# A change to a kernel

A Trainium2 kernel in raw Bass. Each change is traced through the code before it is run; then its result is given, and at the end why.

## The inputs

From the reference program:

~~~python
kernel_name = 'mk_decoder_postln_d1_seqx_r2_098e56'
~~~

The reference program's inputs, by name, type and shape:

~~~text
x: float32 [4, 1024, 512]
ctx_1024: float32 [4, 1024, 512]
mask_BxSxS2_ik1: int32 [4, 1024, 1024]
L0_attn_Wa: float32 [512, 16]
L0_attn_ba: float32 [16]
L0_attn_We: float32 [512, 16]
L0_attn_be: float32 [16]
L0_attn_Wi: float32 [512, 512]
L0_attn_Wo: float32 [512, 512]
L0_attn_Wv: float32 [512, 512]
L0_attn_Wout: float32 [512, 512]
L0_attn_chi: float32 [16]
L0_attn_beta_p: float32 [16]
L0_attn_iv_p: float32 [16]
L0_attn_ov_p: float32 [16]
L0_xattn_Wq: float32 [512, 512]
L0_xattn_bq: float32 [512]
L0_xattn_Wk: float32 [512, 512]
L0_xattn_bk: float32 [512]
L0_xattn_Wv: float32 [512, 512]
L0_xattn_bv: float32 [512]
L0_xattn_Wo: float32 [512, 512]
L0_xattn_bo: float32 [512]
L0_ffn_sim_matrix: float32 [512, 16]
L0_ffn_gates: float32 [16]
L0_ffn_q_proj: float32 [16, 512, 64]
L0_ffn_k_proj: float32 [16, 512, 64]
L0_ffn_v_proj: float32 [16, 512, 64]
L0_ffn_o_proj: float32 [16, 64, 512]
~~~

## The kernel

This version passes the check below. Parts that the changes do not touch are left out, as marked.

~~~python
import math
from contextlib import ExitStack
import concourse.bass as bass
from concourse import mybir
P = 128
B, S, D, H = 4, 1024, 512, 16
DH = D // H
KT = D // P
TT = S // P
CH = 512
NC_ = S // CH
HALF = TT // NC_
PAIRS = H // 2
VW = DH + 2
EPS = 1e-5
SCALE = DH ** -0.5
MASKED = -57344.0 * 16384.0
ABSENT = -1e8
STACK_DMAS = 6
SLOTS = 3
PRING = 4
ALU = mybir.AluOpType
ACT = mybir.ActivationFunctionType
AX = mybir.AxisListType
# ... lines 25 to 29 left out
def attention_steps(masked):
    smax = lambda p: [("smax", p, h, t, c) for h in range(2) for t in range(TT) for c in range(NC_)]
    steps = [("Q", g, c) for g in range(KT) for c in range(NC_)]
# ... lines 33 to 40 left out
    for n, step in enumerate(rest):
# ... lines 42 to 49 left out
    GAPS = 4
# ... lines 51 to 93 left out
def attention(nc, masked, io):
    steps = attention_steps(masked)
    uses = [s for s in steps if s[0] not in ("st", "pv")]
    PER = len(uses) // 2
# ... lines 98 to 100 left out
    with ctx:
# ... lines 102 to 104 left out
        ctx.enter_context(nc.sbuf_tensor(f"arena{int(masked)}", [P, size], mybir.dt.uint8))
        start = -(-base // 64) * 64
        wide = {F32: 4, F32R: 4, BF16: 2, FP8: 1, I32: 4}
        def sb(name, shape, dt=F32, at=None):
            n = wide[dt]
            for k in shape[1:]:
                n *= k
            if at is None:
                at = start + used[0]
                used[0] += -(-n // 64) * 64
                assert used[0] + 64 <= size, (name, used[0], size)
            t = nc.alloc_sbuf_tensor_at(f"{name}_{int(masked)}", shape, dt, offset=at)
            place[name] = at
            return t
        place = {}
        sem = lambda n: ctx.enter_context(nc.semaphore(f"{n}_{int(masked)}"))
# ... lines 121 to 134 left out
        eye = sb("eye", [P, P])
# ... lines 136 to 155 left out
            ones = sb("ones", [P, 1])
# ... lines 157 to 172 left out
        psum = lambda n, shape: ctx.enter_context(nc.psum_tensor(f"{n}_{int(masked)}", shape, F32))
# ... lines 174 to 180 left out
        work_full = [sem(f"work_full{b}") for b in range(2)]
        work_free = [sem(f"work_free{b}") for b in range(2)]
        stage_full = [sem(f"stage_full{b}") for b in range(2)]
        stage_free = sem("stage_free")
# ... lines 185 to 229 left out
        NCH = len(chunks)
        upto = lambda what: max(n for n, c in enumerate(chunks) if c[0] == what) + 1
        def chunk_parts(what, k):
            if what in ("x", "x2"):
                return x_hi[:, k, :], x_lo[:, k, :]
            w = w1 if what in ("wq", "wv") else w0
            half = lambda part: w[:, part, 2 * k:2 * k + 2, :].rearrange("p k n -> p (k n)")
            return half(0), half(1)
        def wait_full(eng, i, step):
            n = use_no[step]
            eng.wait_ge(work_full[n % 2], i * PER + n // 2 + 1)
            return work[n % 2], work_free[n % 2]
        def alone(eng):
            eng.sem_inc(apart, 1)
        def chunks_of(what):
            return [n for n in range(NCH) if chunks[n][0] == what]
        SHARED = len([c for c in chunks if c[0] in shared])
        def nth_in_slot(n):
            return len([m for m in range(n + 1) if m % 2 == n % 2])
        def wait_place(eng, i, what):
            if what == "wq":
                eng.wait_ge(pv_done, 1 + i * PAIRS * TT)
            else:
                eng.wait_ge(proj_done, 1 + i * 4 + 1)
            eng.wait_ge(chunk_ready, i * NCH + chunks_of(what)[0])
# ... lines 255 to 317 left out
                def max_row(p):
                    sp.wait_ge(mrow_ready, i * PAIRS + p + 1)
                    alone(sp)
                    sp.dma_start(stack[3 * DH:3 * DH + 1, p % SLOTS, 0:2, :].bitcast(F32),
                                 mrow[:, :].bitcast(F32)).then_inc(mrow_in[p % SLOTS], 16)
# ... lines 323 to 343 left out
            def split(raw, hi, lo):
                pool.tensor_scalar(hi, raw, 1.0, 0.0, ALU.mult, ALU.add)
                pool.drain()
                return pool.tensor_tensor(lo, raw, hi.bitcast(F32), ALU.subtract)
# ... lines 348 to 435 left out
        def _(pe):
            pe.wait_ge(setup, 3)
            pe.wait_ge(const_in, 16 * (7 if masked else 27))
            with pe.Fori(0, B) as i:
                def parts(out, hi_l, lo_l, hi_r, lo_r):
                    for k in range(KT):
                        for n, (a, b) in enumerate(((hi_l, hi_r), (hi_l, lo_r), (lo_l, hi_r))):
                            last = pe.matmul(out, a(k), b(k), start=(k == 0 and n == 0),
                                             stop=(k == KT - 1 and n == 2))
                    return last
                def smax_ready(p):
                    s = p % SLOTS
                    pe.wait_ge(stacked[s], (i * len(pair_slots[s]) + pair_slots[s].index(p) + 1) * STACK_DMAS * 16)
                for step in steps:
# ... lines 450 to 493 left out
                    if kind in ("Q", "K"):
                        _, g, c = step
                        w = w1 if kind == "Q" else w0
                        if g == 0 and c == 0:
                            pe.wait_ge(chunk_ready, i * NCH + (upto("wq") if kind == "Q" else
                                                               before_group0))
                        last = parts(bank[:, :], lambda k: w[:, 0, k, g * P:(g + 1) * P],
# ... lines 501 to 503 left out
                    elif kind == "V":
                        t = step[1]
                        if t == 0:
                            pe.wait_ge(chunk_ready, i * NCH + upto("wv"))
                        last = parts(bank[:, :], lambda k: x_hi[:, k, t * P:(t + 1) * P],
                                     lambda k: x_lo[:, k, t * P:(t + 1) * P],
# ... lines 510 to 555 left out
                    elif kind == "RZ":
                        pe.wait_ge(vm_ready, i + 1)
                        pe.wait_ge(chunk_ready, i * NCH + upto("wo"))
                        last = parts(bank[:, :], lambda k: vm[:, 0, k, :], lambda k: vm[:, 1, k, :],
                                     lambda k: w0[:, 0, k, :], lambda k: w0[:, 1, k, :])
                    elif kind == "out":
                        t = step[1]
                        if t == 0:
                            pe.wait_ge(chunk_ready, i * NCH + upto("wo"))
                        pe.wait_ge(ct_split, 1 + i * TT + t + 1)
                        last = parts(bank[:, :], lambda k: qk[:, t % 4, k * P:(k + 1) * P],
# ... lines 567 to 574 left out
                    elif kind == "pad":
                        last = pe.matmul(bank[0:2 * TT, 0:P], mm[:, :], neg_eye[:, :], start=True, stop=True)
                    last.then_inc(work_full[n % 2], 1)
                    if step in (("Q", KT - 1, NC_ - 1), ("K", KT - 1, NC_ - 1), ("V", TT - 1), ("out", TT - 1)):
                        pe.drain().then_inc(proj_done, 1)
# ... lines 580 to 582 left out
        def _(act):
# ... lines 584 to 593 left out
            with act.Fori(0, B) as i:
                def split_hi(what):
                    wait_place(act, i, what)
                    alone(act)
                    for n in chunks_of(what):
                        act.wait_ge(stage_full[n % 2], (i * (NCH // 2) + nth_in_slot(n)) * 16)
                        act.activation(chunk_parts(*chunks[n])[0], stage[:, n % 2, :], ACT.Copy).then_inc(hi_split, 1)
                def load_mask_pieces(src, pieces):
                    for n in pieces:
                        t, c = n // NC_ % TT, n % NC_
                        act.wait_ge(mstage_free, 1 + i * 2 * NC_ * TT + max(n - 1, 0))
                        alone(act)
                        act.dma_start(mstage[:, n % 2, :],
                                      src[bass.ds(i, 1), t * P:(t + 1) * P, c * CH:(c + 1) * CH]
                                      .rearrange("b p s -> (b p) s")).then_inc(mstage_full[n % 2], 16)
                for step in steps:
# ... lines 610 to 614 left out
                    if kind in ("Q", "K"):
# ... lines 616 to 629 left out
                        else:
                            act.activation(dst, bank[:, :], ACT.Copy).then_inc(free, 1)
                    elif kind == "EX":
                        c = step[1]
# ... lines 634 to 636 left out
                    elif kind == "mneg":
                        bank, free = wait_full(act, i, step)
                        p = step[1]
                        if p > 0:
                            s = (p - 1) % SLOTS
                            act.wait_ge(mrow_in[s], (i * len(pair_slots[s]) + pair_slots[s].index(p - 1) + 1) * 16)
                        act.activation(mrow[:, :], bank[0:2 * TT, 0:P], ACT.Copy).then_inc(free, 1)
                        act.drain().then_inc(mrow_ready, 1)
                    elif kind == "apx":
                        bank, free = wait_full(act, i, step)
                        _, p, c = step
                        act.wait_ge(u_ready, 1 + (i * PAIRS + p) * NC_)
                        act.activation(apx[:, c, :], bank[:, :], ACT.Copy).then_inc(free, 1)
                        act.drain().then_inc(apx_ready, 1)
                    elif kind == "RZ":
                        bank, free = wait_full(act, i, step)
                        act.activation(rz[:, :], bank[:, :], ACT.Copy).then_inc(free, 1)
                        act.drain().then_inc(rz_ready, 1)
                    elif kind == "pad":
# ... lines 656 to 666 left out
                    elif kind == "xt":
                        t = step[1]
                        if t == 0:
                            for c in range(NC_):
                                half = slice(c * HALF, (c + 1) * HALF)
                                act.wait_ge(var_ready, i * NC_ + c + 1)
                                act.activation(sd[:, half], tmp[:, half], ACT.Sqrt).then_inc(sd_ready, 1)
                        if t == TT - 1:
                            act.wait_ge(x_ready, i * TT + TT)
# ... lines 676 to 679 left out
                        act.activation(xts[:, :, t * P:(t + 1) * P], bank[:, :].rearrange("p (k n) -> p k n", k=KT),
                                       ACT.Copy).then_inc(free, 1)
                        if t % HALF == HALF - 1:
                            c = t // HALF
# ... lines 684 to 691 left out
        def _(dve):
# ... lines 693 to 729 left out
            with dve.Fori(0, B) as i:
                def take_sums(p):
                    alone(dve)
                    dve.drain()
                    dve.wait_ge(pv_done, 1 + i * PAIRS * TT + (p + 1) * TT)
                    for c in range(NC_):
                        if masked:
                            dve.tensor_copy(u[:, c, :], acc[:, c, :]).then_inc(u_ready, 1)
                        else:
                            dve.wait_ge(apx_ready, (i * PAIRS + p) * NC_ + c + 1)
                            dve.tensor_tensor(u[:, c, :], acc[:, c, :], apx[:, c, :], ALU.mult).then_inc(u_ready, 1)
                def split_lo(what):
                    wait_place(dve, i, what)
                    alone(dve)
                    for j, n in enumerate(chunks_of(what)):
                        hi, lo = chunk_parts(*chunks[n])
                        dve.wait_ge(hi_split, i * SHARED + (len(chunks_of("wq")) if what == "x2" else 0) + j + 1)
                        alone(dve)
                        dve.tensor_tensor(lo, stage[:, n % 2, :], hi.bitcast(F32), ALU.subtract)\
                           .then_inc(stage_free, 1)
                        dve.drain().then_inc(chunk_ready, 1)
                def maxima(p):
                    if p > 0:
                        n = use_no[("mneg", p - 1)]
                        dve.wait_ge(work_full[n % 2], i * PER + n // 2 + 1)
                    alone(dve)
                    dve.drain()
# ... lines 757 to 766 left out
                for step in steps:
# ... lines 768 to 786 left out
                    if kind == "V":
# ... lines 788 to 790 left out
                        if masked:
                            dve.tensor_tensor(v_ext[:, t, :, 0:DH], val,
                                              bv[:, :].rearrange("p (h d) -> p h d", h=H), ALU.add).then_inc(free, 1)
                        else:
                            dve.tensor_tensor(v_ext[:, t, :, 0:DH], val,
                                              gate[:, t, :].unsqueeze(2).to_broadcast([P, H, DH]),
                                              ALU.mult).then_inc(free, 1)
                    elif kind == "EX":
                        bank, free = wait_full(dve, i, step)
                        c = step[1]
                        z = gate_t[0:2 * H, c * CH:(c + 1) * CH]
                        dve.tensor_scalar(z, bank[0:2 * H, :], bsm[:, 0:1], -87.0, ALU.add, ALU.max).then_inc(free, 1)
                        dve.drain().then_inc(gate_sum, 1)
                        dve.wait_ge(gate_exp, i * NC_ + c + 1)
# ... lines 805 to 815 left out
                    elif kind == "smax":
# ... lines 817 to 824 left out
                        else:
                            dve.tensor_reduce(mx[:, p % 2, j:j + 1], bank[:, :], AX.X, ALU.max).then_inc(free, 1)
                        if (h, t, c) == (1, TT - 1, NC_ - 1):
                            maxima(p)
# ... lines 829 to 862 left out
                    elif kind == "out":
                        t = step[1]
                        bank, free = wait_full(dve, i, step)
                        if t == 0:
                            dve.wait_ge(res_in, i * 16 + 16)
                        dve.tensor_tensor(y[:, t, :], bank[:, :], y[:, t, :], ALU.add).then_inc(free, 1)
                        dve.drain()
                        dve.bn_stats(stats[:, :], y[:, t, :])
# ... lines 871 to 873 left out
                        if t == HALF or t == TT - 1:
                            half = slice(c * HALF, (c + 1) * HALF)
                            dve.drain()
                            dve.tensor_scalar(tmp[:, half], mv[:, half, 1], EPS, None, ALU.add).then_inc(var_ready, 1)
                        if t in (HALF + 1, TT - 1):
                            dve.wait_ge(sd_ready, i * NC_ + c + 1)
# ... lines 880 to 887 left out
                            dve.tensor_scalar(sd[:, half], sd[:, half], -0.5, 1.5, ALU.mult, ALU.add)
                            dve.drain()
                            dve.tensor_tensor(rstd[:, half], rstd[:, half], sd[:, half], ALU.mult)
                            dve.drain()
                        if t > HALF:
                            ready = range((t - HALF - 1) * 2, (t - HALF) * 2) if t < TT - 1 else range(HALF, TT)
                            for q in ready:
                                dve.tensor_scalar(y[:, q, :], y[:, q, :], mv[:, q, 0:1], rstd[:, q:q + 1],
                                                  ALU.subtract, ALU.mult).then_inc(x_ready, 1)
E = 16
HD = 64
WIDE = E * HD
FK = WIDE // P
RING = 8
INV = HD ** -0.5
def ffn_steps():
    steps = [("SQ",), ("LT", 0), ("LT", 1), ("LG",)] + [("proj", w, t) for w in range(6) for t in range(TT)]
    steps += [("turn", n) for n in range(TT // 2)]
    halves = lambda qt: range(1 if qt < TT // 2 else 2)
    for n in range(TT + 2):
        if 2 <= n:
            steps += [("mixed_t", n - 2, g) for g in range(2)]
        if n < TT:
            steps += [("score", n, c) for c in halves(n)]
        if 1 <= n <= TT:
            steps += [("prob_t", n - 1, c) for c in halves(n - 1)]
        if 2 <= n:
            steps.append(("out", n - 2))
        if 1 <= n <= TT:
            steps.append(("pv", n - 1))
    while len(steps) % RING:
        steps.append(("pad", len(steps) % RING))
    return steps
def expert_layer(nc, io):
    steps = ffn_steps()
    PER = len(steps) // RING
    use_no = {s: n for n, s in enumerate(steps)}
    ctx = ExitStack()
    with ctx:
# ... lines 927 to 929 left out
        ctx.enter_context(nc.sbuf_tensor("arena_e", [P, size], mybir.dt.uint8))
        def sb(name, shape, dt=F32, at=None):
            n = 4
            for k in shape[1:]:
                n *= k
            if at is None:
                at = start + used[0]
                used[0] += -(-n // 64) * 64
                assert used[0] + 64 <= size, (name, used[0], size)
            place[name] = at
            return nc.alloc_sbuf_tensor_at(f"{name}_e", shape, dt, offset=at)
        place = {}
        sem = lambda n: ctx.enter_context(nc.semaphore(f"{n}_e"))
        w_in = sb("w_in", [P, 6, 2, KT, CH], F32R)
        w_out = sb("w_out", [P, 2, FK, D], F32R)
        x = sb("x", [P, 2, KT, S], F32R)
        prob = sb("prob", [P, 2, S], at=place["x"])
        mixed_t = sb("mixed_t", [P, 2, FK, P], F32R, at=place["x"] + 8 * S)
        prob_t = sb("prob_t", [P, TT, P])
        y = sb("y", [P, TT, D])
        w_stage = sb("w_stage", [P, 2, KT, CH], at=place["y"])
        weighted = sb("weighted", [P, 2, CH])
        mixed = sb("mixed", [P, E, HD], at=place["weighted"])
        lg_t = sb("lg_t", [E, S], at=place["weighted"])
        part = sb("part", [P, HD])
        qkv = sb("qkv", [P, 3, TT, HD])
        q_t = sb("q_t", [HD, S])
        k_t = sb("k_t", [HD, S])
        eye = sb("eye", [P, P])
        causal = sb("causal", [P, P])
        lower = sb("lower", [P, E, E])
        squares = sb("squares", [P, 2, S], at=place["q_t"])
        sim_raw = sb("sim_raw", [P, KT, E])
        sim_sq = sb("sim_sq", [P, KT, E])
        sim = sb("sim", [P, 2, KT, E], F32R)
        ones = sb("ones", [P, P])
        norm = sb("norm", [P, 4, E])
        gates = sb("gates", [P, E])
        lg = sb("lg", [P, TT, E])
        rw = sb("rw", [P, TT, E])
        pick = sb("pick", [P, TT, E])
        beats = sb("beats", [P, TT, E, E], at=place["q_t"])
        small = sb("small", [P, 10, TT])
        nmax = sb("nmax", [P, TT, 2])
# ... lines 974 to 979 left out
        rstd = sb("rstd", [P, TT])
        tmp = sb("tmp", [P, TT])
        bank_of = [ctx.enter_context(nc.psum_tensor(f"work{b}_e", [P, CH], F32)) for b in range(RING)]
        const_in = sem("const_in")
        setup = sem("setup")
        apart = sem("apart")
        norm_sem = sem("norm_sem")
        work_full = [sem(f"work_full{b}") for b in range(RING)]
        work_free = [sem(f"work_free{b}") for b in range(RING)]
        stage_full = [sem(f"stage_full{b}") for b in range(2)]
        stage_free = sem("stage_free")
        w_hi = sem("w_hi")
        w_ready = sem("w_ready")
        x_over = sem("x_over")
        x_raw = sem("x_raw")
        x_hi = sem("x_hi")
        squared = sem("squared")
        squares_used = sem("squares_used")
        scores_done = sem("scores_done")
        sums_in = sem("sums_in")
        lt_ready = sem("lt_ready")
        x_ready = sem("x_ready")
        proj_done = sem("proj_done")
        res_in = sem("res_in")
        roots = sem("roots")
        lg_ready = sem("lg_ready")
        exp_ready = sem("exp_ready")
        qkv_ready = sem("qkv_ready")
        turned_in = sem("turned_in")
        masked_in = sem("masked_in")
        prob_ready = sem("prob_ready")
        prob_t_ready = sem("prob_t_ready")
        mixed_ready = sem("mixed_ready")
        hi_ready = sem("hi_ready")
        lo_ready = sem("lo_ready")
        var_ready = sem("var_ready")
        sd_ready = sem("sd_ready")
        y_ready = sem("y_ready")
        stored = sem("stored")
        w_chunks = [w_in[:, w, :, :, :] for w in range(6)]
        w_chunks += [w_out[:, :, n * KT:(n + 1) * KT, :] for n in range(FK // KT)]
        NW = len(w_chunks)
        halves = lambda qt: range(1 if qt < TT // 2 else 2)
        keys = lambda qt, c: min(CH, (qt + 1) * P - c * CH)
        scored = lambda qt: sum(len(halves(q)) for q in range(qt + 1))
        SC = scored(TT - 1)
        def wait_full(eng, i, step):
            n = use_no[step]
            eng.wait_ge(work_full[n % RING], i * PER + n // RING + 1)
            return bank_of[n % RING], work_free[n % RING]
        def alone(eng):
            eng.sem_inc(apart, 1)
        block = ctx.enter_context(nc.Block("experts"))
        @block.sync
        def _(sp):
            for t, src in ((eye, io["eye"]), (causal, io["causal"])):
                sp.dma_start(t[:, :], src).then_inc(const_in, 16)
            sp.dma_start(lower[:, :, :], io["lower"].partition_broadcast(P)).then_inc(const_in, 16)
            sp.dma_start(gates[:, :], io["gates"].partition_broadcast(P)).then_inc(const_in, 16)
            sp.dma_start(sim_raw[:, :, :], io["sim"].rearrange("(k p) e -> p k e", p=P)).then_inc(const_in, 16)
            def load_x(i):
                sp.dma_start(x[:, 1, :, :].bitcast(F32), io["src_t"][bass.ds(i, 1), :, :]
                             .rearrange("b (k p) s -> p (b k) s", p=P)).then_inc(x_raw, 16)
            def load_res(i):
                sp.dma_start(y[:, :, :], io["res"][bass.ds(i, 1), :, :].rearrange("b (t p) d -> p (b t) d", p=P))\
                  .then_inc(res_in, 16)
            def store(i):
                sp.dma_start(io["out"][bass.ds(i, 1), :, :].rearrange("b (t p) d -> p (b t) d", p=P), y[:, :, :])\
                  .then_inc(stored, 16)
            for n in range(NW):
                if n == 1:
                    load_x(0)
                if n >= 2:
                    sp.wait_ge(stage_free, n - 1)
                if n < 6:
                    src = io[("wq", "wk", "wv")[n // 2]][:, (n % 2) * CH:(n % 2 + 1) * CH]
                else:
                    src = io["wo"][(n - 6) * D:(n - 5) * D, :]
                sp.dma_start(w_stage[:, n % 2, :, :], src.rearrange("(k p) n -> p k n", p=P))\
                  .then_inc(stage_full[n % 2], 16)
            sp.wait_ge(stage_free, NW)
            load_res(0)
            sp.wait_ge(setup, 3)
            with sp.Fori(0, B - 1) as i:
                sp.wait_ge(proj_done, i + 1)
                alone(sp)
                load_x(i + 1)
                sp.wait_ge(y_ready, i * TT + TT)
                alone(sp)
                store(i)
                sp.wait_ge(stored, 1 + (i + 1) * 16)
                alone(sp)
                load_res(i + 1)
            sp.wait_ge(y_ready, B * TT)
            store(B - 1)
            sp.wait_ge(stored, 1 + B * 16)
        @block.gpsimd
        def _(pool):
            for count in (*work_free, x_over, squares_used, scores_done, stored):
                pool.sem_inc(count, 1)
            pool.drain().then_inc(setup, 1)
            pool.wait_ge(setup, 3)
            with pool.Fori(0, B) as i:
                pool.wait_ge(scores_done, 1 + i)
                pool.wait_ge(x_raw, i * 16 + 16)
                alone(pool)
                for k in range(KT):
                    if k >= 2:
                        pool.wait_ge(squares_used, 1 + i * KT + k - 1)
                        alone(pool)
                    raw = x[:, 1, k, :].bitcast(F32)
                    pool.tensor_tensor(squares[:, k % 2, :], raw, raw, ALU.mult).then_inc(squared, 1)
        @block.tensor
        def _(pe):
# ... lines 1094 to 1099 left out
            with pe.Fori(0, B) as i:
                def parts(out, hi_l, lo_l, hi_r, lo_r, tiles=KT):
                    for k in range(tiles):
                        for n, (a, b) in enumerate(((hi_l, hi_r), (hi_l, lo_r), (lo_l, hi_r))):
                            last = pe.matmul(out, a(k), b(k), start=(k == 0 and n == 0),
                                             stop=(k == tiles - 1 and n == 2))
                    return last
                for n, step in enumerate(steps):
                    kind = step[0]
                    bank = bank_of[n % RING]
                    pe.wait_ge(work_free[n % RING], 1 + i * PER + n // RING)
                    if kind == "SQ":
                        for k in range(KT):
                            pe.wait_ge(squared, i * KT + k + 1)
                            alone(pe)
                            for t in range(TT):
                                last = pe.matmul(bank[:, k * TT + t:k * TT + t + 1], squares[:, k % 2, t * P:(t + 1) * P],
                                                 ones[:, 0:1], start=True, stop=True)
                            pe.drain().then_inc(squares_used, 1)
                    elif kind == "LT":
                        c = step[1]
                        pe.wait_ge(x_ready, (i + 1) * KT)
                        last = parts(bank[0:E, :], lambda k: sim[:, 0, k, :], lambda k: sim[:, 1, k, :],
                                     lambda k: x[:, 0, k, c * CH:(c + 1) * CH],
                                     lambda k: x[:, 1, k, c * CH:(c + 1) * CH])
                    elif kind == "LG":
                        pe.wait_ge(lt_ready, i + 1)
                        for t in range(TT):
                            last = pe.matmul(bank[:, t * E:(t + 1) * E], lg_t[:, t * P:(t + 1) * P], eye[0:E, 0:E],
                                             start=True, stop=True)
                    elif kind == "proj":
                        _, w, t = step
                        if t == 0:
                            pe.wait_ge(w_ready, w + 1)
                        last = parts(bank[:, :], lambda k: x[:, 0, k, t * P:(t + 1) * P],
                                     lambda k: x[:, 1, k, t * P:(t + 1) * P],
                                     lambda k: w_in[:, w, 0, k, :], lambda k: w_in[:, w, 1, k, :])
                    elif kind == "turn":
                        if step[1] == 0:
                            pe.wait_ge(qkv_ready, i + 1)
                        alone(pe)
                        for j in range(2):
                            for part_ in range(2):
# ... lines 1143 to 1150 left out
                    elif kind == "prob_t":
                        _, qt, c = step
                        pe.wait_ge(prob_ready, i * SC + scored(qt) - len(halves(qt)) + c + 1)
                        for j in range(keys(qt, c) // P):
                            last = pe.transpose(bank[:, j * P:(j + 1) * P],
# ... lines 1156 to 1169 left out
                    elif kind == "out":
                        qt = step[1]
                        pe.wait_ge(lo_ready, (i * TT + qt + 1) * 2)
                        if qt == 0:
                            pe.wait_ge(w_ready, NW)
                        last = parts(bank[:, :], lambda k: mixed_t[:, 0, k, :], lambda k: mixed_t[:, 1, k, :],
                                     lambda k: w_out[:, 0, k, :], lambda k: w_out[:, 1, k, :], FK)
                    elif kind == "pad":
                        last = pe.matmul(bank[:, 0:P], ones[:, :], eye[:, :], start=True, stop=True)
                    (pe.drain() if kind == "SQ" else last).then_inc(work_full[n % RING], 1)
                    if step == ("proj", 5, TT - 1):
                        pe.drain().then_inc(proj_done, 1)
                    if step == ("score", TT - 1, 1):
                        pe.drain().then_inc(scores_done, 1)
                    if step == ("out", TT - 1):
                        pe.drain().then_inc(x_over, 1)
        @block.scalar
        def _(act):
            act.wait_ge(norm_sem, 3)
            act.activation(norm[:, 1, :], norm[:, 0, :], ACT.Sqrt)
            act.drain()
            act.activation(norm[:, 2, :], gates[:, :], ACT.Exp, scale=-1.0)
            act.drain().then_inc(norm_sem, 1)
            act.wait_ge(setup, 3)
            for n, w in enumerate(w_chunks):
                act.wait_ge(stage_full[n % 2], 16 * (n // 2 + 1))
                act.activation(w[:, 0, :, :], w_stage[:, n % 2, :, :], ACT.Copy).then_inc(w_hi, 1)
            with act.Fori(0, B) as i:
                act.wait_ge(x_over, 1 + i)
                act.wait_ge(x_raw, i * 16 + 16)
                alone(act)
                for k in range(KT):
                    act.activation(x[:, 0, k, :], x[:, 1, k, :].bitcast(F32), ACT.Copy).then_inc(x_hi, 1)
                for step in steps:
                    kind = step[0]
                    if kind == "SQ":
                        act.wait_ge(sums_in, i + 1)
                        act.activation(small[:, 1, :], small[:, 0, :], ACT.Sqrt)
                        act.drain().then_inc(roots, 1)
                    elif kind == "LT":
                        bank, free = wait_full(act, i, step)
                        c = step[1]
                        act.activation(lg_t[:, c * CH:(c + 1) * CH], bank[0:E, :], ACT.Copy).then_inc(free, 1)
                        if c == 1:
                            act.drain().then_inc(lt_ready, 1)
                    elif kind == "LG":
                        act.wait_ge(lg_ready, i + 1)
                        act.activation(pick[:, :, :], pick[:, :, :], ACT.Exp)
                        act.drain().then_inc(exp_ready, 1)
                    elif kind == "turn":
                        n = step[1]
                        bank, free = wait_full(act, i, step)
                        act.activation(q_t[:, 2 * n * P:(2 * n + 2) * P], bank[0:HD, 0:2 * P], ACT.Copy)
                        act.activation(k_t[:, 2 * n * P:(2 * n + 2) * P], bank[0:HD, 2 * P:4 * P], ACT.Copy)\
                           .then_inc(free, 1)
                        if n == TT // 2 - 1:
# ... lines 1226 to 1234 left out
                    elif kind == "prob_t":
                        _, qt, c = step
                        bank, free = wait_full(act, i, step)
                        act.activation(prob_t[:, c * 4:c * 4 + keys(qt, c) // P, :].rearrange("p k n -> p (k n)"),
                                       bank[:, 0:keys(qt, c)], ACT.Copy).then_inc(free, 1)
                        if c == halves(qt)[-1]:
                            act.drain().then_inc(prob_t_ready, 1)
                    elif kind == "mixed_t":
                        _, qt, g = step
                        n = use_no[step]
                        act.wait_ge(work_full[n % RING], i * PER + n // RING + 1)
                        act.activation(mixed_t[:, 0, g * 4:g * 4 + 4, :].rearrange("p k n -> p (k n)"),
                                       bank_of[n % RING][:, :], ACT.Copy)
# ... lines 1248 to 1251 left out
                        act.drain().then_inc(free, 1)
                    if step in (("out", HALF), ("out", TT - 1)):
                        c = step[1] // (TT - 1)
                        half = slice(c * HALF, (c + 1) * HALF)
                        act.wait_ge(var_ready, i * NC_ + c + 1)
                        act.activation(sd[:, half], tmp[:, half], ACT.Sqrt).then_inc(sd_ready, 1)
        @block.vector
        def _(dve):
            dve.memset(ones[:, :], 1.0)
            dve.wait_ge(const_in, 16 * 5)
            dve.tensor_tensor(sim_sq[:, :, :], sim_raw[:, :, :], sim_raw[:, :, :], ALU.mult)
            dve.drain().then_inc(setup, 1)
            dve.engine_nop().then_inc(setup, 1)
            dve.engine_nop().then_inc(norm_sem, 1)
            dve.wait_ge(norm_sem, 2)
            dve.tensor_copy(norm[:, 0, :], bank_of[0][:, 0:E])
            dve.tensor_scalar(gates[:, :], gates[:, :], -87.0, None, ALU.max)
            dve.drain().then_inc(norm_sem, 1)
            dve.wait_ge(norm_sem, 4)
            def better_root(out, sq, root, hold):
                dve.tensor_scalar(root, root, 1e-12, None, ALU.max)
                dve.drain()
                dve.reciprocal(hold, root)
                dve.drain()
                dve.tensor_tensor(hold, hold, sq, ALU.mult)
                dve.drain()
                dve.tensor_tensor(hold, hold, root, ALU.add)
                dve.drain()
                dve.tensor_scalar(out, hold, 0.5, 1e-12, ALU.mult, ALU.max)
                dve.drain()
            better_root(norm[:, 1, :], norm[:, 0, :], norm[:, 1, :], norm[:, 3, :])
            dve.reciprocal(norm[:, 1, :], norm[:, 1, :])
            dve.drain()
            dve.tensor_tensor(sim_sq[:, :, :], sim_raw[:, :, :], norm[:, 1, :].unsqueeze(1).to_broadcast([P, KT, E]),
                              ALU.mult)
            dve.tensor_scalar(norm[:, 2, :], norm[:, 2, :], 1.0, None, ALU.add)
            dve.drain()
            dve.reciprocal(gates[:, :], norm[:, 2, :])
            dve.tensor_copy(sim[:, 0, :, :], sim_sq[:, :, :])
            dve.drain()
            dve.tensor_tensor(sim[:, 1, :, :], sim_sq[:, :, :], sim[:, 0, :, :].bitcast(F32), ALU.subtract)
            dve.drain().then_inc(norm_sem, 1)
            for n, w in enumerate(w_chunks):
                dve.wait_ge(w_hi, n + 1)
                dve.tensor_tensor(w[:, 1, :, :], w_stage[:, n % 2, :, :], w[:, 0, :, :].bitcast(F32), ALU.subtract)\
                   .then_inc(stage_free, 1)
                dve.drain().then_inc(w_ready, 1)
            with dve.Fori(0, B) as i:
                for k in range(KT):
                    dve.wait_ge(x_hi, i * KT + k + 1)
                    dve.wait_ge(squared, i * KT + k + 1)
                    alone(dve)
                    lo = x[:, 1, k, :]
                    dve.tensor_tensor(lo, lo.bitcast(F32), x[:, 0, k, :].bitcast(F32), ALU.subtract)
                    dve.drain().then_inc(x_ready, 1)
                for step in steps:
                    kind = step[0]
                    if kind == "SQ":
                        bank, free = wait_full(dve, i, step)
                        dve.tensor_reduce(small[:, 0, :], bank[:, 0:KT * TT].rearrange("p (k t) -> p t k", k=KT), AX.X,
                                          ALU.add).then_inc(free, 1)
                        dve.drain().then_inc(sums_in, 1)
                    elif kind == "LG":
                        bank, free = wait_full(dve, i, step)
                        dve.wait_ge(roots, i + 1)
                        alone(dve)
                        better_root(small[:, 1, :], small[:, 0, :], small[:, 1, :], small[:, 2, :])
                        dve.reciprocal(small[:, 1, :], small[:, 1, :])
                        dve.drain()
                        dve.tensor_tensor(lg[:, :, :], bank[:, 0:TT * E].rearrange("p (t e) -> p t e", t=TT),
                                          small[:, 1, :].unsqueeze(2).to_broadcast([P, TT, E]), ALU.mult)\
                           .then_inc(free, 1)
                        dve.drain()
                        dve.tensor_tensor(lg[:, :, :], lg[:, :, :], gates[:, :].unsqueeze(1).to_broadcast([P, TT, E]),
                                          ALU.subtract)
                        dve.drain()
                        for t in range(TT):
                            me = lg[:, t, :].unsqueeze(2).to_broadcast([P, E, E])
                            other = lg[:, t, :].unsqueeze(1).to_broadcast([P, E, E])
# ... lines 1331 to 1424 left out
                    elif kind == "mixed_t":
# ... lines 1426 to 1429 left out
                        dve.tensor_tensor(dst(1), bank_of[n % RING][:, :], dst(0).bitcast(F32), ALU.subtract)\
                           .then_inc(work_free[n % RING], 1)
                        dve.drain().then_inc(lo_ready, 1)
                    elif kind == "out":
                        t = step[1]
                        bank, free = wait_full(dve, i, step)
                        if t == 0:
                            dve.wait_ge(res_in, i * 16 + 16)
                            alone(dve)
                        dve.tensor_tensor(y[:, t, :], bank[:, :], y[:, t, :], ALU.add).then_inc(free, 1)
                        dve.drain()
                        dve.bn_stats(stats[:, :], y[:, t, :])
# ... lines 1442 to 1444 left out
                        if t == HALF or t == TT - 1:
                            half = slice(c * HALF, (c + 1) * HALF)
                            dve.drain()
                            dve.tensor_scalar(tmp[:, half], mv[:, half, 1], EPS, None, ALU.add).then_inc(var_ready, 1)
                        if t in (HALF + 1, TT - 1):
                            dve.wait_ge(sd_ready, i * NC_ + c + 1)
# ... lines 1451 to 1462 left out
                        if t > HALF:
                            ready = range((t - HALF - 1) * 2, (t - HALF) * 2) if t < TT - 1 else range(HALF, TT)
                            for q in ready:
                                dve.tensor_scalar(y[:, q, :], y[:, q, :], mv[:, q, 0:1], rstd[:, q:q + 1],
                                                  ALU.subtract, ALU.mult).then_inc(y_ready, 1)
def constants():
    import numpy as np
    eye = np.eye(P, dtype=np.float32)
# ... lines 1471 to 1486 left out
def turned(a, axes):
    import numpy as np
    return np.ascontiguousarray(np.transpose(a, axes))
def program(nc, ins, out):
    scratch = lambda name, shape: nc.dram_tensor(name, shape, F32).ap()
# ... lines 1492 to 1495 left out
        wv=ins["L0_attn_Wv"], wo=ins["L0_attn_Wout"], wo_swapped=ins["Wout_swapped"],
# ... lines 1497 to 1507 left out
        wk=ins["k_proj_t"], wv=ins["v_proj_t"], wo=ins["o_proj"], out=out, eye=ins["eye"],
        causal=ins["causal"], lower=ins["lower"]))
def kernel(**inputs):
# ... lines 1511 to 1530 left out
    ins = {name: nc.dram_tensor(name, a.shape, mybir.dt.from_np(a.dtype), kind="ExternalInput").ap()
           for name, a in arrays.items()}
    out = nc.dram_tensor("out", (B, S, D), F32, kind="ExternalOutput").ap()
# ... lines 1534 to 1537 left out
~~~

## The check

Each version is built for the chip and then run in the instruction-level simulator with its race detector on. The run must end, and the outputs must be finite and agree with the reference within bounds. A version can fail by a data race, a semaphore race, a deadlock, NaN or inf, wrong values, a read of memory that it has not written, or a refusal by the build. The simulator fills memory that was never written with NaN and refuses most reads of bytes that still belong to an earlier tile. The race detector takes semaphore waits and drains, with what follows from them, as order. Queue order serves between TensorE's matmuls and transposes, except in the row-tile case below; on another engine it does not order a compute instruction's write after an earlier compute instruction's read, whatever the distance. It also counts as data races, when nothing orders them, two engines on one PSUM bank and 32-partition quadrant, reads included; two matmuls from different row tiles of one tiling mode into one bank and quadrant; and two Pool instructions in which different Q7 cores both read or both write the same 16 partitions, the cores being counted from each operand's start partition. A wait on an engine's compute instruction covers its earlier compute instructions. Most reads of SBUF or PSUM bytes last written under another tensor's name are refused, padding included.

## Change 1, to the kernel above

~~~diff
--- before.py
+++ after.py
@@ -894,6 +894,8 @@
                             for q in ready:
                                 dve.tensor_scalar(y[:, q, :], y[:, q, :], mv[:, q, 0:1], rstd[:, q:q + 1],
                                                   ALU.subtract, ALU.mult).then_inc(x_ready, 1)
+SUM = 32
+WS, WK = 4, 2
 E = 16
 HD = 64
 WIDE = E * HD
@@ -901,20 +903,20 @@
 RING = 8
 INV = HD ** -0.5
 def ffn_steps():
-    steps = [("SQ",), ("LT", 0), ("LT", 1), ("LG",)] + [("proj", w, t) for w in range(6) for t in range(TT)]
+    steps = [("SQ", 0), ("SQ", 1), ("LT", 0), ("LT", 1), ("LG",)] + [("proj", w, t) for w in range(6) for t in range(TT)]
     steps += [("turn", n) for n in range(TT // 2)]
     halves = lambda qt: range(1 if qt < TT // 2 else 2)
     for n in range(TT + 2):
         if 2 <= n:
             steps += [("mixed_t", n - 2, g) for g in range(2)]
+        if 1 <= n <= TT:
+            steps += [("prob_t", n - 1, c) for c in halves(n - 1)]
         if n < TT:
             steps += [("score", n, c) for c in halves(n)]
         if 1 <= n <= TT:
-            steps += [("prob_t", n - 1, c) for c in halves(n - 1)]
+            steps.append(("pv", n - 1))
         if 2 <= n:
             steps.append(("out", n - 2))
-        if 1 <= n <= TT:
-            steps.append(("pv", n - 1))
     while len(steps) % RING:
         steps.append(("pad", len(steps) % RING))
     return steps
@@ -947,10 +949,10 @@
         mixed_t = sb("mixed_t", [P, 2, FK, P], F32R, at=place["x"] + 8 * S)
         prob_t = sb("prob_t", [P, TT, P])
         y = sb("y", [P, TT, D])
-        w_stage = sb("w_stage", [P, 2, KT, CH], at=place["y"])
+        w_stage = sb("w_stage", [P, WS, WK, CH], at=place["y"])
         weighted = sb("weighted", [P, 2, CH])
         mixed = sb("mixed", [P, E, HD], at=place["weighted"])
-        lg_t = sb("lg_t", [E, S], at=place["weighted"])
+        lg_t = sb("lg_t", [SUM + 1, S], at=place["weighted"])
         part = sb("part", [P, HD])
         qkv = sb("qkv", [P, 3, TT, HD])
         q_t = sb("q_t", [HD, S])
@@ -986,7 +988,7 @@
         norm_sem = sem("norm_sem")
         work_full = [sem(f"work_full{b}") for b in range(RING)]
         work_free = [sem(f"work_free{b}") for b in range(RING)]
-        stage_full = [sem(f"stage_full{b}") for b in range(2)]
+        stage_full = [sem(f"stage_full{b}") for b in range(WS)]
         stage_free = sem("stage_free")
         w_hi = sem("w_hi")
         w_ready = sem("w_ready")
@@ -996,7 +998,6 @@
         squared = sem("squared")
         squares_used = sem("squares_used")
         scores_done = sem("scores_done")
-        sums_in = sem("sums_in")
         lt_ready = sem("lt_ready")
         x_ready = sem("x_ready")
         proj_done = sem("proj_done")
@@ -1016,13 +1017,15 @@
         sd_ready = sem("sd_ready")
         y_ready = sem("y_ready")
         stored = sem("stored")
-        w_chunks = [w_in[:, w, :, :, :] for w in range(6)]
-        w_chunks += [w_out[:, :, n * KT:(n + 1) * KT, :] for n in range(FK // KT)]
+        w_chunks = [w_in[:, w, :, k:k + WK, :] for w in range(6) for k in range(0, KT, WK)]
+        w_chunks += [w_out[:, :, k:k + WK, :] for k in range(0, FK, WK)]
         NW = len(w_chunks)
         halves = lambda qt: range(1 if qt < TT // 2 else 2)
         keys = lambda qt, c: min(CH, (qt + 1) * P - c * CH)
         scored = lambda qt: sum(len(halves(q)) for q in range(qt + 1))
         SC = scored(TT - 1)
+        def turned_logits(bank):
+            return bank[:, 0:TT * (SUM + 1)].rearrange("p (t e) -> p t e", t=TT)
         def wait_full(eng, i, step):
             n = use_no[step]
             eng.wait_ge(work_full[n % RING], i * PER + n // RING + 1)
@@ -1047,16 +1050,18 @@
                 sp.dma_start(io["out"][bass.ds(i, 1), :, :].rearrange("b (t p) d -> p (b t) d", p=P), y[:, :, :])\
                   .then_inc(stored, 16)
             for n in range(NW):
-                if n == 1:
+                if n == WS:
                     load_x(0)
-                if n >= 2:
-                    sp.wait_ge(stage_free, n - 1)
-                if n < 6:
-                    src = io[("wq", "wk", "wv")[n // 2]][:, (n % 2) * CH:(n % 2 + 1) * CH]
+                if n >= WS:
+                    sp.wait_ge(stage_free, n - WS + 1)
+                w, k = n // (KT // WK), n % (KT // WK) * WK
+                if w < 6:
+                    src = io[("wq", "wk", "wv")[w // 2]][k * P:(k + WK) * P, (w % 2) * CH:(w % 2 + 1) * CH]
                 else:
-                    src = io["wo"][(n - 6) * D:(n - 5) * D, :]
-                sp.dma_start(w_stage[:, n % 2, :, :], src.rearrange("(k p) n -> p k n", p=P))\
-                  .then_inc(stage_full[n % 2], 16)
+                    k = (n - 6 * KT // WK) * WK
+                    src = io["wo"][k * P:(k + WK) * P, :]
+                sp.dma_start(w_stage[:, n % WS, :, :], src.rearrange("(k p) n -> p k n", p=P))\
+                  .then_inc(stage_full[n % WS], 16)
             sp.wait_ge(stage_free, NW)
             load_res(0)
             sp.wait_ge(setup, 3)
@@ -1108,14 +1113,18 @@
                     kind = step[0]
                     bank = bank_of[n % RING]
                     pe.wait_ge(work_free[n % RING], 1 + i * PER + n // RING)
-                    if kind == "SQ":
+                    if step == ("SQ", 1):
                         for k in range(KT):
                             pe.wait_ge(squared, i * KT + k + 1)
                             alone(pe)
-                            for t in range(TT):
-                                last = pe.matmul(bank[:, k * TT + t:k * TT + t + 1], squares[:, k % 2, t * P:(t + 1) * P],
-                                                 ones[:, 0:1], start=True, stop=True)
+                            for c in range(NC_):
+                                last = pe.matmul(bank_of[n - 1 + c][SUM:SUM + 32, :], ones[:, 0:32],
+                                                 squares[:, k % 2, c * CH:(c + 1) * CH],
+                                                 start=(k == 0), stop=(k == KT - 1), skip_group_check=True)
                             pe.drain().then_inc(squares_used, 1)
+                        pe.drain().then_inc(work_full[n - 1], 1)
+                    elif kind == "SQ":
+                        continue
                     elif kind == "LT":
                         c = step[1]
                         pe.wait_ge(x_ready, (i + 1) * KT)
@@ -1125,12 +1134,12 @@
                     elif kind == "LG":
                         pe.wait_ge(lt_ready, i + 1)
                         for t in range(TT):
-                            last = pe.matmul(bank[:, t * E:(t + 1) * E], lg_t[:, t * P:(t + 1) * P], eye[0:E, 0:E],
-                                             start=True, stop=True)
+                            last = pe.matmul(bank[:, t * (SUM + 1):(t + 1) * (SUM + 1)], lg_t[:, t * P:(t + 1) * P],
+                                             eye[0:SUM + 1, 0:SUM + 1], start=True, stop=True)
                     elif kind == "proj":
                         _, w, t = step
                         if t == 0:
-                            pe.wait_ge(w_ready, w + 1)
+                            pe.wait_ge(w_ready, (w + 1) * KT // WK)
                         last = parts(bank[:, :], lambda k: x[:, 0, k, t * P:(t + 1) * P],
                                      lambda k: x[:, 1, k, t * P:(t + 1) * P],
                                      lambda k: w_in[:, w, 0, k, :], lambda k: w_in[:, w, 1, k, :])
@@ -1176,7 +1185,7 @@
                                      lambda k: w_out[:, 0, k, :], lambda k: w_out[:, 1, k, :], FK)
                     elif kind == "pad":
                         last = pe.matmul(bank[:, 0:P], ones[:, :], eye[:, :], start=True, stop=True)
-                    (pe.drain() if kind == "SQ" else last).then_inc(work_full[n % RING], 1)
+                    last.then_inc(work_full[n % RING], 1)
                     if step == ("proj", 5, TT - 1):
                         pe.drain().then_inc(proj_done, 1)
                     if step == ("score", TT - 1, 1):
@@ -1192,8 +1201,8 @@
             act.drain().then_inc(norm_sem, 1)
             act.wait_ge(setup, 3)
             for n, w in enumerate(w_chunks):
-                act.wait_ge(stage_full[n % 2], 16 * (n // 2 + 1))
-                act.activation(w[:, 0, :, :], w_stage[:, n % 2, :, :], ACT.Copy).then_inc(w_hi, 1)
+                act.wait_ge(stage_full[n % WS], 16 * (n // WS + 1))
+                act.activation(w[:, 0, :, :], w_stage[:, n % WS, :, :], ACT.Copy).then_inc(w_hi, 1)
             with act.Fori(0, B) as i:
                 act.wait_ge(x_over, 1 + i)
                 act.wait_ge(x_raw, i * 16 + 16)
@@ -1203,16 +1212,20 @@
                 for step in steps:
                     kind = step[0]
                     if kind == "SQ":
-                        act.wait_ge(sums_in, i + 1)
-                        act.activation(small[:, 1, :], small[:, 0, :], ACT.Sqrt)
-                        act.drain().then_inc(roots, 1)
+                        bank, free = wait_full(act, i, step)
+                        c = step[1]
+                        act.activation(lg_t[SUM:SUM + 1, c * CH:(c + 1) * CH], bank[SUM:SUM + 1, :],
+                                       ACT.Copy).then_inc(free, 1)
                     elif kind == "LT":
                         bank, free = wait_full(act, i, step)
                         c = step[1]
-                        act.activation(lg_t[:, c * CH:(c + 1) * CH], bank[0:E, :], ACT.Copy).then_inc(free, 1)
+                        act.activation(lg_t[0:E, c * CH:(c + 1) * CH], bank[0:E, :], ACT.Copy).then_inc(free, 1)
                         if c == 1:
                             act.drain().then_inc(lt_ready, 1)
                     elif kind == "LG":
+                        bank, free = wait_full(act, i, step)
+                        act.activation(small[:, 1, :], turned_logits(bank)[:, :, SUM], ACT.Sqrt)
+                        act.drain().then_inc(roots, 1)
                         act.wait_ge(lg_ready, i + 1)
                         act.activation(pick[:, :, :], pick[:, :, :], ACT.Exp)
                         act.drain().then_inc(exp_ready, 1)
@@ -1258,6 +1271,7 @@
         @block.vector
         def _(dve):
             dve.memset(ones[:, :], 1.0)
+            dve.memset(weighted[:, :, :], 0.0)
             dve.wait_ge(const_in, 16 * 5)
             dve.tensor_tensor(sim_sq[:, :, :], sim_raw[:, :, :], sim_raw[:, :, :], ALU.mult)
             dve.drain().then_inc(setup, 1)
@@ -1293,7 +1307,7 @@
             dve.drain().then_inc(norm_sem, 1)
             for n, w in enumerate(w_chunks):
                 dve.wait_ge(w_hi, n + 1)
-                dve.tensor_tensor(w[:, 1, :, :], w_stage[:, n % 2, :, :], w[:, 0, :, :].bitcast(F32), ALU.subtract)\
+                dve.tensor_tensor(w[:, 1, :, :], w_stage[:, n % WS, :, :], w[:, 0, :, :].bitcast(F32), ALU.subtract)\
                    .then_inc(stage_free, 1)
                 dve.drain().then_inc(w_ready, 1)
             with dve.Fori(0, B) as i:
@@ -1306,19 +1320,15 @@
                     dve.drain().then_inc(x_ready, 1)
                 for step in steps:
                     kind = step[0]
-                    if kind == "SQ":
+                    if kind == "LG":
                         bank, free = wait_full(dve, i, step)
-                        dve.tensor_reduce(small[:, 0, :], bank[:, 0:KT * TT].rearrange("p (k t) -> p t k", k=KT), AX.X,
-                                          ALU.add).then_inc(free, 1)
-                        dve.drain().then_inc(sums_in, 1)
-                    elif kind == "LG":
-                        bank, free = wait_full(dve, i, step)
+                        dve.tensor_copy(small[:, 0, :], turned_logits(bank)[:, :, SUM])
                         dve.wait_ge(roots, i + 1)
                         alone(dve)
                         better_root(small[:, 1, :], small[:, 0, :], small[:, 1, :], small[:, 2, :])
                         dve.reciprocal(small[:, 1, :], small[:, 1, :])
                         dve.drain()
-                        dve.tensor_tensor(lg[:, :, :], bank[:, 0:TT * E].rearrange("p (t e) -> p t e", t=TT),
+                        dve.tensor_tensor(lg[:, :, :], turned_logits(bank)[:, :, 0:E],
                                           small[:, 1, :].unsqueeze(2).to_broadcast([P, TT, E]), ALU.mult)\
                            .then_inc(free, 1)
                         dve.drain()
~~~

### Trace

1. The diff, hunk by hunk.
- Constants: `SUM = 32`, `WS, WK = 4, 2`.
- `ffn_steps`: two SQ steps, so LT moves to banks 2 and 3 and LG to bank 4; `prob_t` goes ahead of `score`, `pv` ahead of `out`.
- `w_stage` becomes [P, 4, 2, CH] on `y`; `lg_t` grows to [33, S] on `weighted`.
- `stage_full` has four semaphores; `sums_in` is removed.
- `w_chunks`: 12 + 4 = 16 chunks; `turned_logits` views a bank as [P, 8, 33].
- SP: loads through four slots, waits `stage_free >= n - 3`.
- PE SQ: matmuls into partitions 32 to 63 of banks 0 and 1; `work_full[0]` raised by a drain.
- PE LG: 33 rows of `lg_t`, 264 columns; `w_ready` threshold doubled.
- PE: `last.then_inc(work_full[n % RING], 1)` for every kind.
- ACT: slot index `n % WS`; SQ copies row 32 into `lg_t`; LG reads the bank for the Sqrt.
- DVE: memset of `weighted`; slot index; SQ reduce removed; a copy from the LG bank added.

2. Step count. Before: 4 + 48 + 4 = 56, plus 16 mixed_t, 12 score, 12 prob_t, 8 out, 8 pv = 112, no pad. After: 113, padded with 7 to 120, PER = 15. The pad step now occurs. PE's pad branch is printed. The reader that frees a pad bank may be the ACT branch whose printed end, `act.drain().then_inc(free, 1)`, follows the left-out lines 1248 to 1251; its head is left out, so it is not judged.

3. Weight ring. `w_stage` is 4·2·512·4 = 16384 bytes, the size of `y` (8·512·4). For n = 0: w = 0, k = 0; n = 1: w = 0, k = 2; n = 11: w = 5, k = 2; n = 12: `6 * KT // WK` = 12, k = 0; n = 15: k = 6, rows 768 to 1023 of `wo`. These match `w_chunks`. Does load 4 overwrite slot 0 early? It waits `stage_free >= 1`, raised by DVE's subtract of chunk 0, which waited `w_hi >= 1` from ACT's copy. Both readers are done. Load 15 waits 12, so chunk 11 in slot 3 is done. ACT waits `stage_full[n % 4] >= 16 * (n // 4 + 1)`, with one DMA in flight per slot. `(w + 1) * KT // WK` gives 2 for w = 0 and 12 for w = 5. The ring holds.

4. PE at SQ. Step n = 0 waits `work_free[0] >= 1 + 15i` and continues. Step n = 1 waits `work_free[1]`, so both banks are free before the first matmul. The output is [32, 512] at partition 32, `ones[:, 0:32]` is the stationary operand, and the moving operand has 512 columns. That is one bank per matmul and a legal column tile start. Each bank holds one group, started at k = 0. `work_full[0]` comes from the drain and `work_full[1]` from `last`, which is the k = 3, c = 1 matmul into bank 1. That increment can fire before `work_full[0]`, but every matmul into bank 1 is then complete. Counts stay at one per use.

5. ACT at SQ. It waits `work_full[0]` and `work_full[1]`, copies partition 32 to partition 32 of `lg_t`, and frees each bank once. The LT copies follow, and `act.drain().then_inc(lt_ready, 1)` at c = 1 covers all four writes before PE's LG reads. Is the write ordered after DVE's memset of the same bytes? The memset precedes `dve.drain().then_inc(setup, 1)`, and ACT waits `setup >= 3`, which needs all three increments. It is ordered.

6. Rows of `lg_t` read at LG. PE reads `lg_t[:, t*P:(t+1)*P]`, partitions 0 to 32. ACT writes rows 0 to 15 (`lg_t[0:E, ...]`) and row 32. Who writes rows 16 to 31 under the name `lg_t`? No printed line does. The last writer before it on trip 0 is `dve.memset(weighted[:, :, :], 0.0)`, under the name `weighted`. The check refuses most reads of bytes last written under another tensor's name. This read is refused when it runs, on trip 0, unless something stops the run earlier. Since `lg_t` had 16 rows before the change and no hunk adds a write, the omitted lines cannot supply it.

7. When that read runs. PE's LG matmuls wait `lt_ready >= 1` and are the producers of `work_full[4]`. Everything at LG on ACT and DVE waits for `work_full[4] >= 1`. So the read in step 6 comes strictly before anything in step 8.

8. Bank 4 at LG. ACT: `wait_full(act, i, step)`, then Sqrt of `turned_logits(bank)[:, :, SUM]`, partitions 0 to 127. DVE: `wait_full(dve, i, step)`, then `dve.tensor_copy(small[:, 0, :], turned_logits(bank)[:, :, SUM])`, and only after it `dve.wait_ge(roots, i + 1)`. Does anything order the two reads? Both wait on the same count, `work_full[4] >= 15i + 1`, and neither waits on the other. The Trainium skill, "PSUM — Partial Sum Buffer", states that ScalarE and VectorE on one bank and quadrant collide even when both only read. The check counts it as a data race. It is certain, but it lies behind step 6. DVE's later read for `lg` follows `roots`, which follows ACT's drain, and that one is ordered; the bank is freed once, by DVE.

9. Neighbours on DVE. The new copy writes `small[:, 0, :]`, and `better_root` reads it as `sq` after two `dve.drain()` calls, which closes that read-after-write. The removed SQ block took `sums_in` with it, along with its only waiter.

10. Before LG on trip 0. Pool's squares use `squared` and `squares_used` as before: PE still raises `squares_used` four times per trip after drains. `load_x(0)` now sits at n = 4, ahead of the first `stage_free` wait, so `x_raw` arrives without dependence on DVE. Bank 0 is read by DVE in setup (`norm[:, 0, :]`); the PE waits at lines 1094 to 1099 are left out. PE's first SQ matmul now writes bank 0 quadrant 1 only, a subset of the partitions the old SQ wrote at the same point, and its wait list is not shortened. No earlier fault shows. The build has legal operands: outputs fit one bank, partition starts are 0 or 32, and `lg_t` takes no new space.

11. Reordered tail. `prob_t` for n − 1 before `score` n, and `pv` before `out`, depend on counts in omitted score and pv lines. These are reached only after LG and cannot come first.

12. Ranking. Two faults are certain on trip 0. The read of `lg_t` rows 16 to 31, last written as `weighted`, is met at PE's LG matmul. The bank 4 conflict between ACT's Sqrt and DVE's copy can only happen after those matmuls complete. The forecast is a refused read of bytes that belong to another tensor, with the PSUM race as the second candidate should that read be let through.

Verdict before the run: it reads memory that it has not written, or goes out of bounds (chance of passing: 3 in 100).

### Result

The version read memory that it had not written, or went out of bounds.

~~~text
RuntimeError: Attempt to read data for sbuf tensor lg_t_e_12481 (id: 89) accessed memory that's potentially conflicting with
  - weighted_e_12479 (line 942, 
~~~

## Trying a fix

Step 6 found this fault. The cut message names `lg_t_e_12481` as the tensor read and `weighted_e_12479` (line 942) as the conflicting one: rows 16 to 31. Later trips write `weighted` and `mixed` there again, so a repair must fill those rows each trip. Step 8's bank race needs mending too.

~~~diff
--- before.py
+++ after.py
@@ -1119,5 +1119,5 @@
                             alone(pe)
                             for c in range(NC_):
-                                last = pe.matmul(bank_of[n - 1 + c][SUM:SUM + 32, :], ones[:, 0:32],
+                                last = pe.matmul(bank_of[n - 1 + c][0:SUM + 32, :], ones[:, 0:SUM + 32],
                                                  squares[:, k % 2, c * CH:(c + 1) * CH],
                                                  start=(k == 0), stop=(k == KT - 1), skip_group_check=True)
@@ -1215,6 +1215,7 @@
                         bank, free = wait_full(act, i, step)
                         c = step[1]
-                        act.activation(lg_t[SUM:SUM + 1, c * CH:(c + 1) * CH], bank[SUM:SUM + 1, :],
+                        act.activation(lg_t[:, c * CH:(c + 1) * CH], bank[0:SUM + 1, :],
                                        ACT.Copy).then_inc(free, 1)
+                        act.drain()
                     elif kind == "LT":
                         bank, free = wait_full(act, i, step)
@@ -1272,5 +1273,4 @@
         def _(dve):
             dve.memset(ones[:, :], 1.0)
-            dve.memset(weighted[:, :, :], 0.0)
             dve.wait_ge(const_in, 16 * 5)
             dve.tensor_tensor(sim_sq[:, :, :], sim_raw[:, :, :], sim_raw[:, :, :], ALU.mult)
@@ -1323,7 +1323,7 @@
                     if kind == "LG":
                         bank, free = wait_full(dve, i, step)
-                        dve.tensor_copy(small[:, 0, :], turned_logits(bank)[:, :, SUM])
                         dve.wait_ge(roots, i + 1)
                         alone(dve)
+                        dve.tensor_copy(small[:, 0, :], turned_logits(bank)[:, :, SUM])
                         better_root(small[:, 1, :], small[:, 0, :], small[:, 1, :], small[:, 2, :])
                         dve.reciprocal(small[:, 1, :], small[:, 1, :])
~~~

The sums now fill partitions 0 to 63, so ACT writes all 33 rows of `lg_t` on every trip with finite values. A drain precedes the LT overwrite of rows 0 to 15, and the zeros of `eye` cancel rows 16 to 31 in the columns used. DVE reads bank 4 only after `roots`. No count or space total moves. What remains is the reordered tail and the pad steps, whose waits lie partly in left-out lines. Chance of passing: 77 in 100.

The patched version passed the check.

The pass confirms the patch as a whole, which was not run on a chip; none of its four hunks was tested alone. It cures the refused read: ACT writes all 33 rows of `lg_t` on every trip. It gives up the overlap of ACT's Sqrt with DVE's copy and adds `act.drain()` before the LT overwrite. "Later trips write `weighted` and `mixed` there again" is only likely, since their writers are left out. That a repair "must fill those rows" is stricter than the rule: a read by PE that left rows 16 to 31 out would not be refused for them either.

## Why change 1 failed

The check refuses most reads of bytes last written under another tensor's name. Before the change `lg_t` had 16 rows, and ACT copied all of them on each trip. After it PE's LG matmuls read 33 rows, of which ACT wrote only 0 to 15 and 32; on trip 0 rows 16 to 31 had been written last by the memset of `weighted`.

On a chip trip 0 would read zeros. Later trips would read leftovers of `weighted` or `mixed`, which meet zeros of `eye` in the columns used, harmless only while finite (not run); their writers are left out.

The trace in hindsight. Step 6 decided it, and step 7 rightly placed that read ahead of the bank 4 conflict of step 8. That conflict was not reached by the failing run, and the patched version removes it together with the first fault, so no run shows it alone. Steps 2 (pad reader), 10 (PE waits before the loop) and 11 rested on left-out lines. The pass of the patched version shows no fault under the check in the pad steps, the PE waits or the reordered tail; it does not test step 5's memset, which the patch takes out.

To carry over. When a change widens a tensor that is placed over another tensor's bytes, list the rows that each later read covers and see that the last write to each was made under the name that is read; a memset through the other name does not count for the check.
